# A change to a kernel

A Trainium2 kernel in Tile for eight cores. Each change is traced through the code before it is run; then its result is given, and at the end why.

## The inputs

From the reference program:

~~~python
kernel_name = 'mk_adaln_d2_jaxref_r8_c28d15'
~~~

The reference program's inputs, by name, type and shape, before any split over the cores:

~~~text
L0_attn_x: bfloat16 [16, 256, 128]
L0_attn_Wg: bfloat16 [1, 128]
L0_attn_bg: bfloat16 [1]
L0_attn_Wout: bfloat16 [128, 128]
L0_attn_bout: bfloat16 [128]
L0_ffn_m1: bfloat16 [128, 64]
L0_ffn_m2: bfloat16 [64, 8, 64]
L0_ffn_mb: bfloat16 [8, 64]
L0_ffn_w1: bfloat16 [128, 8, 64]
L0_ffn_w2: bfloat16 [64, 8, 128]
L0_ffn_b2: bfloat16 [128]
L0_c: bfloat16 [16, 128]
L0_wmod: bfloat16 [128, 768]
L1_attn_wq: bfloat16 [1024, 128]
L1_attn_wk: bfloat16 [1024, 128]
L1_attn_wv: bfloat16 [1024, 128]
L1_attn_wo: bfloat16 [128, 1024]
L1_ffn_U1: bfloat16 [128, 32]
L1_ffn_V1: bfloat16 [32, 512]
L1_ffn_b1: bfloat16 [512]
L1_ffn_U2: bfloat16 [512, 32]
L1_ffn_V2: bfloat16 [32, 128]
L1_ffn_b2: bfloat16 [128]
L1_c: bfloat16 [16, 128]
L1_wmod: bfloat16 [128, 768]
~~~

## The kernel

This version passes the check below.

~~~python
import ml_dtypes
import numpy as np
import concourse.bass as bass
import concourse.tile as tile
from concourse import mybir
BF = mybir.dt.bfloat16
F32 = mybir.dt.float32
I32 = mybir.dt.int32
ALU = mybir.AluOpType
AF = mybir.ActivationFunctionType
AX = mybir.AxisListType
NEG = -1.0e30
def input_shard_spec():
    s = ("core_a", "core_b", "hbm")
    return {
        "L0_attn_x": (s, None, None),
        "L0_c": (s, None),
        "L1_c": (s, None),
    }
def _consts():
    r = np.arange(128)
    eye = np.eye(128)
    imod = eye.copy()
    imod[0, :] = 1.0
    row0 = np.zeros((128, 128))
    row0[0, :] = 1.0
    n = r % 64
    o = (n % 8) * 8 + n // 8
    swp = (n // 8) * 8 + (n % 8 + 4) % 8
    src = np.where(r < 64, n, swp)
    dup = (src[:, None] == src[None, :]).astype(np.float64)
    inv = 1.0 / 10000.0 ** (np.arange(0, 64, 2) / 64.0)
    ang = np.arange(256)[None, :] * inv[:, None]
    cos = np.cos(ang)[o % 32]
    sin = np.sin(ang)[o % 32] * np.where(o < 32, 1.0, -1.0)[:, None]
    rope = np.where(r[:, None] < 64, cos, sin)
    tk = np.where(r[:, None] > r[None, :], NEG, 0.0)
    tq = np.where(r[None, :] > r[:, None], NEG, 0.0)
    cst = np.concatenate([eye, imod, row0, dup, rope, tk, tq], axis=1)
    return cst.astype(np.float32).astype(ml_dtypes.bfloat16)
def kernel(tc: tile.TileContext, ins: dict, outs: list) -> None:
    nc = tc.nc
    out = outs[0]
    cst_d = nc.inline_tensor(_consts(), name="cst")
    with (
        tc.sbuf_pool(name="con", bufs=1) as con,
        tc.sbuf_pool(name="wk", bufs=2) as wk,
        tc.psum_pool(name="pa", bufs=2) as pa,
        tc.psum_pool(name="pb", bufs=2) as pb,
        tc.tile_pool(name="dr", bufs=2, space=bass.MemoryType.DRAM) as dr,
    ):
        def mma(dt=F32, n=512):
            return pa.tile([128, n], dt, name="mma", tag="a")
        def mmb(dt=F32, n=512):
            return pb.tile([128, n], dt, name="mmb", tag="b")
        mmx = (mma, mmb)
        stp = {}
        s0_guard = tc.psum_pool(name="ps0", bufs=4)
        stp["s0"] = s0_guard.__enter__()
        def s0(dt=F32, n=512):
            return stp["s0"].tile([128, n], dt, name="s0", tag="s0")
        def st(dt=F32, n=1024):
            return stp["st"].tile([128, n], dt, name="st", tag="st")
        warm = con.tile([128, 1], F32, name="warm")
        nc.vector.memset(warm[:], 0.0)
        x_nat = con.tile([128, 2, 2, 128], BF, name="x_nat")
        cst = con.tile([128, 1024], BF, name="cst_sb")
        wmod = con.tile([128, 2, 768], BF, name="wmod")
        cols = con.tile([128, 5], BF, name="cols")
        cT = con.tile([128, 2, 2], BF, name="cT")
        def xload(b):
            nc.sync.dma_start(
                out=x_nat[:, b, :, :].rearrange("p i d -> p (i d)"),
                in_=ins["L0_attn_x"][b, :, :].rearrange("(p i) d -> p (i d)", i=2),
            )
        xload(0)
        nc.scalar.dma_start(out=cT[:, 0, :], in_=ins["L0_c"][:, :].rearrange("b k -> k b"))
        nc.scalar.dma_start(out=cT[:, 1, :], in_=ins["L1_c"][:, :].rearrange("b k -> k b"))
        xload(1)
        nc.scalar.activation(warm[:], warm[:], AF.Tanh)
        nc.sync.dma_start(out=wmod[:, 0, :], in_=ins["L0_wmod"][:, :])
        nc.sync.dma_start(out=cst[:, 0:128], in_=cst_d[:, 0:128])
        nc.gpsimd.dma_start(out=cols[:, 0:1], in_=ins["L0_attn_Wg"][:, :].rearrange("o d -> d o"))
        nc.gpsimd.dma_start(out=cols[:, 1:2], in_=ins["L0_attn_bg"][:].partition_broadcast(128))
        wout = con.tile([128, 128], BF, name="wout")
        nc.sync.dma_start(out=wout[:], in_=ins["L0_attn_Wout"][:, :])
        m1 = con.tile([128, 64], BF, name="m1")
        nc.sync.dma_start(out=m1[:], in_=ins["L0_ffn_m1"][:, :])
        m2 = con.tile([64, 512], BF, name="m2")
        nc.sync.dma_start(out=m2[:], in_=ins["L0_ffn_m2"][:, :, :].rearrange("l x y -> l (x y)"))
        w1 = con.tile([128, 512], BF, name="w1")
        nc.sync.dma_start(out=w1[:], in_=ins["L0_ffn_w1"][:, :, :].rearrange("l x y -> l (x y)"))
        w2n = con.tile([128, 4, 128], BF, name="w2n")
        for jj in range(2):
            nc.sync.dma_start(out=w2n[jj * 64 : (jj + 1) * 64, :, :], in_=ins["L0_ffn_w2"][:, jj::2, :])
        nc.sync.dma_start(out=wmod[:, 1, :], in_=ins["L1_wmod"][:, :])
        nc.sync.dma_start(out=cst[:, 128:1024], in_=cst_d[:, 128:1024])
        wn = con.tile([128, 3, 8, 128], BF, name="wn")
        for i, k in enumerate(("L1_attn_wq", "L1_attn_wk", "L1_attn_wv")):
            nc.sync.dma_start(out=wn[:, i, :, :], in_=ins[k][:, :].rearrange("(p j) d -> p j d", j=8))
        won = con.tile([128, 1024], BF, name="won")
        nc.sync.dma_start(out=won[:], in_=ins["L1_attn_wo"][:, :])
        ident = cst[:, 0:128]
        imod = cst[:, 128:256]
        row0 = cst[:, 256:384]
        dup = cst[:, 384:512]
        rope = cst[:, 512:768]
        tk = cst[:, 768:896]
        tq = cst[:, 896:1024]
        ident32 = con.tile([128, 128], F32, name="ident32")
        ones = con.tile([128, 128], BF, name="ones")
        mhalf = con.tile([128, 2], F32, name="mhalf")
        nc.vector.memset(mhalf[:], -0.5)
        nc.vector.memset(ones[:], 1.0)
        wrm = con.tile([128, 512], BF, name="wrm")
        nc.vector.memset(wrm[:], 0.0)
        for _ in range(5):
            pwm = s0()
            for _ in range(2):
                nc.tensor.matmul(pwm[:], lhsT=ones[:], rhs=wrm[:], start=True, stop=True)
        vt = {}
        for b in range(2):
            vt[b] = con.tile([128, 2, 16, 65], BF, name="vt%d" % b)
            nc.vector.memset(vt[b][:, :, :, 64:65], 1.0)
        pows = []
        last = {}
        def ln_stats(src_i, tagp):
            mv = wk.tile([128, 2, 2], F32, name="mv", tag="mv" + tagp)
            for i in range(2):
                s6 = wk.tile([128, 6], F32, name="s6", tag="s6" + tagp)
                nc.vector.bn_stats(s6[:], src_i(i))
                nc.vector.bn_aggr(mv[:, i, :], s6[:])
            rs = wk.tile([128, 2], F32, name="rs", tag="rs" + tagp)
            ve = wk.tile([128, 2], F32, name="ve", tag="ve" + tagp)
            last["ve"] = nc.vector.tensor_scalar(ve[:], mv[:, :, 1], 1e-5, None, ALU.add).ins
            pw = nc.gpsimd.tensor_tensor(rs[:], ve[:], mhalf[:], ALU.pow)
            pows.append(pw.ins)
            return mv, rs
        def ln_apply(dst, src_i, mv, rs):
            for i in range(2):
                last["apply"] = nc.vector.tensor_scalar(
                    dst[:, i, :], src_i(i), mv[:, i, 0:1], rs[:, i : i + 1], ALU.subtract, ALU.mult
                ).ins
        th = con.tile([128, 4], F32, name="th")
        cTf = cT[:].rearrange("k l b -> k (l b)")
        nc.scalar.activation(th[:], cTf, AF.Tanh, scale=0.5)
        sil = con.tile([128, 4], F32, name="sil")
        nc.vector.scalar_tensor_tensor(sil[:], th[:], 1.0, cTf, ALU.add, ALU.mult)
        sT = con.tile([128, 2, 4], BF, name="sT")
        nc.vector.tensor_scalar(sT[:, 0, :], sil[:], 0.5, None, ALU.mult)
        nc.vector.scalar_tensor_tensor(sT[:, 1, :], sil[:], 0.5, sT[:, 0, :], ALU.mult, ALU.subtract)
        modT = con.tile([128, 2, 6, 2], F32, name="modT")
        c1 = con.tile([128, 2, 2, 2], F32, name="c1")
        gcol = con.tile([128, 2, 2, 2], F32, name="gcol")
        dg = con.tile([128, 2, 2, 2, 128], BF, name="dg")
        gB = con.tile([128, 2, 2, 128], BF, name="gB")
        def mods(l):
            pmod = mma()
            for j in range(6):
                nc.tensor.matmul(
                    pmod[:, j * 4 : j * 4 + 4].rearrange("d (z b) -> d z b", z=2),
                    lhsT=wmod[:, l, j * 128 : (j + 1) * 128],
                    rhs=sT[:, :, 2 * l : 2 * l + 2],
                    start=(j == 0),
                    stop=True,
                    skip_group_check=True,
                )
            nc.vector.tensor_reduce(
                modT[:, l, :, :], pmod[:, 0:24].rearrange("d (j z b) -> d j b z", z=2, b=2), AX.X, ALU.add
            )
            nc.vector.tensor_scalar(c1[:, l, :, :], modT[:, l, 1::3, :], 1.0, None, ALU.add)
            g = modT[:, l, 2::3, :]
            sg = wk.tile([128, 2, 2], F32, name="sg")
            nc.vector.tensor_scalar(sg[:], g, 0.0, 2.0, ALU.is_ge, ALU.mult)
            ab = wk.tile([128, 2, 2], F32, name="ab")
            nc.vector.scalar_tensor_tensor(ab[:], g, -1.0, g, ALU.mult, ALU.max)
            nc.vector.tensor_scalar(ab[:], ab[:], 0.25, None, ALU.max)
            nc.vector.scalar_tensor_tensor(gcol[:, l, :, :], sg[:], -1.0, ab[:], ALU.add, ALU.mult)
        def diags(l, g):
            for b in range(2):
                nc.vector.tensor_scalar(dg[:, l, g, b, :], ident, gcol[:, l, g, b : b + 1], None, ALU.mult)
            if g == 1:
                pg = mmb()
                nc.tensor.matmul(
                    pg[:, 0:256],
                    lhsT=ones[:],
                    rhs=dg[:, l, 1, :, :].rearrange("k b e -> k (b e)"),
                    start=True,
                    stop=True,
                )
                nc.scalar.copy(gB[:, l, :, :].rearrange("k b e -> k (b e)"), pg[:, 0:256])
        bgh = con.tile([128, 1], F32, name="bgh")
        woutT = con.tile([128, 2, 128], BF, name="woutT")
        M32 = con.tile([128, 512], F32, name="M32")
        w2g = con.tile([128, 2, 4, 128], BF, name="w2g")
        mbB = con.tile([128, 512], BF, name="mbB")
        res0 = {}
        def w_out():
            nc.vector.tensor_scalar(bgh[:], cols[:, 1:2], 0.5, None, ALU.mult)
            diags(0, 0)
            pw = mmb()
            nc.tensor.matmul(
                pw[:, 0:256],
                lhsT=wout[:],
                rhs=dg[:, 0, 0, :, :].rearrange("k b e -> k (b e)"),
                start=True,
                stop=True,
            )
            nc.scalar.activation(woutT[:].rearrange("k b e -> k (b e)"), pw[:, 0:256], AF.Copy, scale=0.5)
            nc.vector.tensor_copy(ident32[:], ident)
        def w_ffn0():
            ptm = mma(BF, 1024)
            nc.tensor.transpose(ptm[0:64, 0:128], m1[:], ident)
            m1T = con.tile([64, 128], BF, name="m1T")
            nc.scalar.copy(m1T[:], ptm[0:64, 0:128])
            pM = mmb()
            nc.tensor.matmul(pM[:], lhsT=m1T[:], rhs=m2[:], start=True, stop=True)
            nc.scalar.copy(M32[:], pM[:])
            diags(0, 1)
        def w_gate():
            for b in range(2):
                nc.vector.tensor_tensor(
                    w2g[:, b, :, :], w2n[:], gB[:, 0, b, :].unsqueeze(1).to_broadcast([128, 4, 128]), ALU.mult
                )
        def l0(b):
            mm = mmx[b]
            mv, rs = ln_stats(lambda i: x_nat[:, b, i, :], "a")
            yield
            xn0 = wk.tile([128, 2, 128], BF, name="xn")
            ln_apply(xn0, lambda i: x_nat[:, b, i, :], mv, rs)
            yield
            pt = mm(BF, 1024)
            for i in range(2):
                nc.tensor.transpose(pt[:, i * 128 : (i + 1) * 128], xn0[:, i, :], ident)
            h0 = wk.tile([128, 256], BF, name="h0")
            nc.scalar.activation(
                h0[:].rearrange("d (p i) -> d i p", i=2),
                pt[:, 0:256].rearrange("d (i p) -> d i p", i=2),
                AF.Identity,
                bias=modT[:, 0, 0, b : b + 1],
                scale=c1[:, 0, 0, b : b + 1],
            )
            pz = mm()
            nc.tensor.matmul(pz[:, 0:256], lhsT=cols[:, 0:1].to_broadcast([128, 128]), rhs=h0[:], start=True, stop=True)
            tg = wk.tile([128, 256], F32, name="tg")
            nc.scalar.activation(tg[:], pz[:, 0:256], AF.Tanh, bias=bgh[:], scale=0.5)
            yield
            ga = wk.tile([128, 256], F32, name="ga")
            nc.vector.tensor_scalar(ga[:], tg[:], -0.5, 0.5, ALU.mult, ALU.add)
            gx = wk.tile([128, 256], F32, name="gx")
            nc.vector.scalar_tensor_tensor(gx[:], tg[:], 1.0, h0[:], ALU.add, ALU.mult)
            H2 = wk.tile([128, 256], BF, name="H2")
            last["scan"] = nc.vector.tensor_tensor_scan(H2[:], ga[:], gx[:], 0.0, ALU.mult, ALU.add).ins
            yield
            px = mm()
            for i in range(2):
                o = px[:, i * 128 : (i + 1) * 128]
                nc.tensor.matmul(o, lhsT=ident, rhs=x_nat[:, b, i, :], start=(i == 0), stop=False, skip_group_check=True)
                nc.tensor.matmul(
                    o,
                    lhsT=cols[:, 2:3].to_broadcast([128, 128]),
                    rhs=dg[:, 0, 0, b, :],
                    start=False,
                    stop=False,
                    skip_group_check=True,
                )
            for i in range(2):
                o = px[:, i * 128 : (i + 1) * 128]
                nc.tensor.matmul(o, lhsT=H2[:, i::2], rhs=woutT[:, b, :], start=False, stop=True, skip_group_check=True)
            x1 = wk.tile([128, 2, 128], F32, name="x1")
            nc.scalar.copy(x1[:].rearrange("p i d -> p (i d)"), px[:, 0:256])
            mv, rs = ln_stats(lambda i: x1[:, i, :], "b")
            yield
            xn1 = wk.tile([128, 2, 128], F32, name="xn1")
            ln_apply(xn1, lambda i: x1[:, i, :], mv, rs)
            pt = mm()
            for i in range(2):
                nc.tensor.transpose(pt[:, i * 128 : (i + 1) * 128], xn1[:, i, :], ident32[:])
            hf = wk.tile([128, 256], F32, name="hf")
            nc.scalar.activation(
                hf[:], pt[:, 0:256], AF.Identity, bias=modT[:, 0, 3, b : b + 1], scale=c1[:, 0, 1, b : b + 1]
            )
            hhi = wk.tile([128, 256], BF, name="hhi")
            last["hhi"] = nc.vector.tensor_copy(hhi[:], hf[:]).ins
            yield
            ams = []
            for i in range(2):
                sl = slice(i * 128, (i + 1) * 128)
                plg = s0()[:]
                pmid = s0()[:]
                nc.tensor.matmul(plg, lhsT=ident, rhs=mbB[:], start=True, stop=False)
                nc.tensor.matmul(plg, lhsT=hf[:, sl], rhs=M32[:], start=False, stop=True)
                nc.tensor.matmul(pmid, lhsT=hhi[:, sl], rhs=w1[:], start=True, stop=True)
                mx = wk.tile([128, 8], F32, name="mx")
                lg3 = plg.rearrange("t (x y) -> t x y", x=8)
                nc.vector.tensor_reduce(mx[:], lg3, AX.X, ALU.max)
                oh = wk.tile([128, 512], BF, name="oh")
                nc.vector.tensor_tensor(
                    oh[:].rearrange("t (x y) -> t x y", x=8),
                    lg3,
                    mx[:].unsqueeze(2).to_broadcast([128, 8, 64]),
                    ALU.is_ge,
                )
                rl = wk.tile([128, 512], BF, name="rl")
                nc.scalar.activation(rl[:], pmid, AF.Relu)
                am = wk.tile([128, 512], BF, name="am")
                (nc.gpsimd if i == 0 else nc.vector).tensor_tensor(am[:], oh[:], rl[:], ALU.mult)
                ams.append(am)
                yield
            pres = mm()
            for i in range(2):
                nc.tensor.matmul(
                    pres[:, i * 128 : (i + 1) * 128],
                    lhsT=cols[:, 3:4].to_broadcast([128, 128]),
                    rhs=dg[:, 0, 1, b, :],
                    start=(i == 0),
                    stop=False,
                    skip_group_check=True,
                )
            for i in range(2):
                am = ams[i]
                pat = mm(BF, 1024)
                for c in range(4):
                    nc.tensor.transpose(pat[:, c * 128 : (c + 1) * 128], am[:, c * 128 : (c + 1) * 128], ident)
                aT = wk.tile([128, 4, 128], BF, name="aT")
                nc.scalar.copy(aT[:].rearrange("f c t -> f (c t)"), pat[:, 0:512])
                for c in range(4):
                    nc.tensor.matmul(
                        pres[:, i * 128 : (i + 1) * 128],
                        lhsT=aT[:, c, :],
                        rhs=w2g[:, b, c, :],
                        start=False,
                        stop=(c == 3),
                        skip_group_check=True,
                    )
                yield
            x2 = con.tile([128, 2, 128], F32, name="x2_%d" % b)
            nc.vector.tensor_tensor(
                x2[:].rearrange("p i d -> p (i d)"), pres[:, 0:256], x1[:].rearrange("p i d -> p (i d)"), ALU.add
            )
            mv, rs = ln_stats(lambda i: x2[:, i, :], "c")
            yield
            xn = wk.tile([128, 2, 128], BF, name="xn2")
            ln_apply(xn, lambda i: x2[:, i, :], mv, rs)
            pt = mm(BF, 1024)
            for i in range(2):
                nc.tensor.transpose(pt[:, i * 128 : (i + 1) * 128], xn[:, i, :], ident)
            h2 = con.tile([128, 256], BF, name="h2_%d" % b)
            nc.scalar.activation(
                h2[:].rearrange("d (p i) -> d i p", i=2),
                pt[:, 0:256].rearrange("d (i p) -> d i p", i=2),
                AF.Identity,
                bias=modT[:, 1, 0, b : b + 1],
                scale=c1[:, 1, 0, b : b + 1],
            )
            res0[b] = (x2, h2)
            yield
        wqk = con.tile([128, 2, 16, 2, 64], BF, name="wqk")
        wvT = con.tile([128, 1024], BF, name="wvT")
        woT = con.tile([128, 8, 2, 128], BF, name="woT")
        w1c = con.tile([128, 512], BF, name="w1c")
        w2c = con.tile([128, 4, 2, 128], BF, name="w2c")
        b1B = con.tile([128, 512], BF, name="b1B")
        def l1_wqkv(i):
            pw3 = s0(BF, 1024)
            for hf in range(2):
                for j in range(hf * 4, hf * 4 + 4):
                    nc.tensor.transpose(pw3[:, j * 128 : (j + 1) * 128], wn[:, i, j, :], ident)
                js = slice(hf * 4, hf * 4 + 4)
                if i < 2:
                    src = pw3[:, hf * 512 : hf * 512 + 512].rearrange("d (j h r) -> d h j r", j=4, r=8)
                    for v in range(2):
                        dst = wqk[:, i, :, v, :].rearrange("d h (j r) -> d h j r", j=8)[:, :, js, :]
                        nc.scalar.copy(dst, src)
                else:
                    nc.scalar.copy(
                        wvT[:].rearrange("d (p j) -> d p j", j=8)[:, :, js],
                        pw3[:, hf * 512 : hf * 512 + 512].rearrange("d (j p) -> d p j", j=4),
                    )
        def l1_wo(q):
            pw4 = s0()
            for j in range(2):
                nc.tensor.matmul(
                    pw4[:, j * 256 : (j + 1) * 256],
                    lhsT=won[:, (q * 2 + j) * 128 : (q * 2 + j + 1) * 128],
                    rhs=dg[:, 1, 0, :, :].rearrange("k b e -> k (b e)"),
                    start=(j == 0),
                    stop=True,
                    skip_group_check=True,
                )
            nc.scalar.copy(woT[:, q * 2 : q * 2 + 2, :, :].rearrange("k j b e -> k (j b e)"), pw4[:])
        u1 = con.tile([128, 32], BF, name="u1")
        v1 = con.tile([32, 512], BF, name="v1")
        u2 = con.tile([128, 4, 32], BF, name="u2")
        v2 = con.tile([32, 128], BF, name="v2")
        def l1_loads():
            nc.sync.dma_start(out=u1[:], in_=ins["L1_ffn_U1"][:, :])
            nc.sync.dma_start(out=v1[:], in_=ins["L1_ffn_V1"][:, :])
            nc.sync.dma_start(out=u2[:], in_=ins["L1_ffn_U2"][:, :].rearrange("(c p) r -> p c r", p=128))
            nc.sync.dma_start(out=v2[:], in_=ins["L1_ffn_V2"][:, :])
            nc.gpsimd.dma_start(out=cols[:, 4:5], in_=ins["L1_ffn_b2"][:].unsqueeze(1))
            nc.gpsimd.dma_start(out=b1B[:], in_=ins["L1_ffn_b1"][:].partition_broadcast(128))
        uT = con.tile([32, 640], BF, name="uT")
        v2g = con.tile([32, 2, 128], BF, name="v2g")
        def wf_a():
            pu = s0(BF, 1024)
            nc.tensor.transpose(pu[0:32, 0:128], u1[:], ident)
            for c in range(4):
                nc.tensor.transpose(pu[0:32, 128 + c * 128 : 256 + c * 128], u2[:, c, :], ident)
            nc.vector.tensor_copy(uT[:], pu[0:32, 0:640])
            nc.vector.tensor_tensor(
                v2g[:], v2[:].unsqueeze(1).to_broadcast([32, 2, 128]), gB[0:32, 1, :, :], ALU.mult
            )
        def wf_b():
            pw1 = s0()
            nc.tensor.matmul(pw1[:], lhsT=uT[:, 0:128], rhs=v1[:], start=True, stop=True)
            nc.scalar.copy(w1c[:], pw1[:])
        def wf_c(q):
            pw2 = s0()
            for c in range(2):
                nc.tensor.matmul(
                    pw2[:, c * 256 : (c + 1) * 256],
                    lhsT=uT[:, 128 + (q * 2 + c) * 128 : 256 + (q * 2 + c) * 128],
                    rhs=v2g[:].rearrange("r b e -> r (b e)"),
                    start=(c == 0),
                    stop=True,
                    skip_group_check=True,
                )
            nc.scalar.copy(w2c[:, q * 2 : q * 2 + 2, :, :].rearrange("k j b e -> k (j b e)"), pw2[:])
        rcl = con.tile([128, 2, 8, 4], F32, name="rcl")
        qst, kd = {}, {}
        for b in range(2):
            qst[b] = con.tile([128, 16, 256], BF, name="qst%d" % b)
            kd[b] = con.tile([128, 16, 256], BF, name="kd%d" % b)
        ropb = rope.unsqueeze(1).to_broadcast([128, 2, 256])
        kps = {}
        def proj(b, j):
            h2 = res0[b][1]
            for w in range(2):
                pd = mma()
                for u in range(2):
                    nc.tensor.matmul(
                        pd[:, u * 256 : (u + 1) * 256],
                        lhsT=wqk[:, w, 2 * j + u, :, :].rearrange("d v o -> d (v o)"),
                        rhs=h2[:],
                        start=(u == 0),
                        stop=True,
                        skip_group_check=True,
                    )
                pd3 = pd[:].rearrange("p (u t) -> p u t", u=2)
                if w == 0:
                    nc.vector.tensor_tensor(qst[b][:, 2 * j : 2 * j + 2, :], pd3, ropb, ALU.mult)
                else:
                    kp = wk.tile([128, 2, 256], BF, name="kp", bufs=3)
                    nc.vector.tensor_tensor(kp[:], pd3, ropb, ALU.mult)
                    kps[b, j] = kp
            if j < 4:
                kt, hf2 = j % 2, j // 2
                pv = mmb()
                nc.tensor.matmul(
                    pv[:],
                    lhsT=h2[:, kt * 128 : (kt + 1) * 128],
                    rhs=wvT[:, hf2 * 512 : (hf2 + 1) * 512],
                    start=True,
                    stop=True,
                )
                nc.scalar.copy(
                    vt[b][:, kt, hf2 * 8 : hf2 * 8 + 8, 0:64], pv[:].rearrange("t (h d) -> t h d", d=64)
                )
        def kdup(b, j):
            pk = mmb()
            nc.tensor.matmul(
                pk[:], lhsT=dup, rhs=kps.pop((b, j))[:].rearrange("p u t -> p (u t)"), start=True, stop=True
            )
            nc.scalar.copy(kd[b][:, 2 * j : 2 * j + 2, :].rearrange("p u t -> p (u t)"), pk[:])
        def max_pass(b, mt):
            nc.vector.memset(mt[:, :, 128:256], 0.0)
            nc.vector.tensor_copy(mt[:, :, 0:128], tk.unsqueeze(1).to_broadcast([128, 16, 128]))
            nc.vector.tensor_copy(mt[:, :, 256:384], tk.unsqueeze(1).to_broadcast([128, 16, 128]))
            mneg = wk.tile([128, 2, 16], BF, name="mneg")
            for j in range(8):
                for t in range(2):
                    p1 = mma()
                    p1v = p1[:].rearrange("q (h k) -> q h k", h=2)
                    for h in range(2):
                        nc.tensor.matmul(
                            p1v[:, h, 0 : 128 * (t + 1)],
                            lhsT=qst[b][:, 2 * j + h, t * 128 : (t + 1) * 128],
                            rhs=kd[b][:, 2 * j + h, 0 : 128 * (t + 1)],
                            start=(h == 0),
                            stop=False,
                            skip_group_check=True,
                        )
                    nc.tensor.matmul(
                        p1v[:, :, 128 * t : 128 * (t + 1)],
                        lhsT=ident,
                        rhs=tq.unsqueeze(1).to_broadcast([128, 2, 128]),
                        start=False,
                        stop=True,
                        skip_group_check=True,
                    )
                    nc.vector.tensor_reduce(
                        mneg[:, t, j * 2 : j * 2 + 2], p1v[:, :, 0 : 128 * (t + 1)], AX.X, ALU.max, negate=True
                    )
            pmt = mma(BF, 1024)
            nc.tensor.transpose(pmt[0:32, 0:128], mneg[:].rearrange("q t h -> q (t h)"), ident)
            mrow = wk.tile([32, 128], BF, name="mrow")
            nc.vector.tensor_copy(mrow[:], pmt[0:32, 0:128])
            md = dr.tile([32, 128], BF, name="md")
            nc.sync.dma_start(out=md[:], in_=mrow[:])
            nc.sync.dma_start(out=mt[0:1, :, 0:128], in_=md[0:16, :].unsqueeze(0))
            nc.sync.dma_start(out=mt[0:1, :, 128:256], in_=md[16:32, :].unsqueeze(0))
            nc.sync.dma_start(out=mt[0:1, :, 256:384], in_=md[16:32, :].unsqueeze(0))
        pes, ons, oTs = {}, {}, {}
        def smax(b, j, mt=None):
            ps = st()
            psA = ps[:, 0:512].rearrange("k (s h q) -> k h s q", s=2, h=2)
            psB = ps[:, 512:768].rearrange("k (h q) -> k h q", h=2)
            hs = slice(2 * j, 2 * j + 2)
            if mt is not None:
                nc.tensor.matmul(
                    psA,
                    lhsT=imod,
                    rhs=mt[:, hs, 0:256].rearrange("k h (s q) -> k h s q", s=2),
                    start=True,
                    stop=False,
                    skip_group_check=True,
                )
                nc.tensor.matmul(
                    psB, lhsT=imod, rhs=mt[:, hs, 256:384], start=True, stop=False, skip_group_check=True
                )
            for h in range(2):
                first = mt is None and h == 0
                nc.tensor.matmul(
                    psA[:, h, :, :],
                    lhsT=kd[b][:, 2 * j + h, 0:128],
                    rhs=qst[b][:, 2 * j + h, :].rearrange("k (s q) -> k s q", s=2),
                    start=first,
                    stop=True,
                    skip_group_check=True,
                )
                nc.tensor.matmul(
                    psB[:, h, :],
                    lhsT=kd[b][:, 2 * j + h, 128:256],
                    rhs=qst[b][:, 2 * j + h, 128:256],
                    start=first,
                    stop=True,
                    skip_group_check=True,
                )
            pe = wk.tile([128, 768], BF, name="pe", bufs=4)
            pes[b, j] = pe
            last["exp"] = nc.scalar.activation(pe[:], ps[:, 0:768], AF.Exp, scale=0.125).ins
            dgv = pe[:].rearrange("k (g c) -> k g c", g=3)[:, 0::2, :].rearrange("k g (h q) -> k g h q", h=2)
            nc.gpsimd.affine_select(
                out=dgv,
                in_=dgv,
                pattern=[[0, 2], [0, 2], [1, 128]],
                compare_op=ALU.is_ge,
                fill=0.0,
                base=0,
                channel_multiplier=-1,
            )
        def pvm(b, j):
            if j == 0:
                ons[b] = wk.tile([128, 2, 1024], BF, name="on")
                oTs[b] = wk.tile([128, 8, 256], BF, name="oT")
            on, oT, pe = ons[b], oTs[b], pes.pop((b, j))
            pv = mmb()
            for h in range(2):
                hh = 2 * j + h
                o0 = pv[:, (h * 2) * 65 : (h * 2) * 65 + 65]
                o1 = pv[:, (h * 2 + 1) * 65 : (h * 2 + 1) * 65 + 65]
                for k, (o, lo, kt) in enumerate(
                    (
                        (o0, h * 128, 0),
                        (o1, 256 + h * 128, 0),
                        (o1, 512 + h * 128, 1),
                    )
                ):
                    nc.tensor.matmul(
                        o,
                        lhsT=pe[:, lo : lo + 128],
                        rhs=vt[b][:, kt, hh, :],
                        start=(h == 0 and k == 0),
                        stop=(k != 1),
                        skip_group_check=True,
                    )
            pvv = pv[:, 0:260].rearrange("q (h t e) -> q t h e", h=2, t=2)
            rc = rcl[:, b, j, :].rearrange("q (t h) -> q t h", t=2)
            nc.vector.reciprocal(rc, pvv[:, :, :, 64])
            nc.vector.tensor_tensor(
                on[:, :, j * 128 : (j + 1) * 128].rearrange("q t (h d) -> q t h d", h=2),
                pvv[:, :, :, 0:64],
                rc.unsqueeze(3).to_broadcast([128, 2, 2, 64]),
                ALU.mult,
            )
        def otr(b, j, eng):
            on, oT = ons[b], oTs[b]
            pot = mmb(BF, 1024)
            for jj in range(2):
                for t in range(2):
                    c = (j - 1 + jj) * 128
                    nc.tensor.transpose(
                        pot[:, jj * 256 + t * 128 : jj * 256 + t * 128 + 128], on[:, t, c : c + 128], ident
                    )
            dst = oT[:, j - 1 : j + 1, :].rearrange("d j q -> d (j q)")
            if eng == 0:
                nc.scalar.copy(dst, pot[:, 0:512])
            else:
                nc.vector.tensor_copy(dst, pot[:, 0:512])
        res1 = {}
        def post(b):
            x2, oT = res0[b][0], oTs[b]
            px3 = mma()
            for j in range(8):
                for i in range(2):
                    nc.tensor.matmul(
                        px3[:, i * 128 : (i + 1) * 128],
                        lhsT=oT[:, j, i::2],
                        rhs=woT[:, j, b, :],
                        start=(j == 0 and i == 0),
                        stop=(j == 7),
                        skip_group_check=True,
                    )
            x3 = wk.tile([128, 2, 128], F32, name="x3")
            nc.vector.tensor_tensor(
                x3[:].rearrange("p i d -> p (i d)"), px3[:, 0:256], x2[:].rearrange("p i d -> p (i d)"), ALU.add
            )
            mv, rs = ln_stats(lambda i: x3[:, i, :], "d")
            yield
            xn = wk.tile([128, 2, 128], BF, name="xn3")
            ln_apply(xn, lambda i: x3[:, i, :], mv, rs)
            pt = mma(BF, 1024)
            for i in range(2):
                nc.tensor.transpose(pt[:, i * 128 : (i + 1) * 128], xn[:, i, :], ident)
            h3 = wk.tile([128, 256], BF, name="h3")
            nc.vector.tensor_scalar(
                h3[:], pt[:, 0:256], c1[:, 1, 1, b : b + 1], modT[:, 1, 3, b : b + 1], ALU.mult, ALU.add
            )
            res1[b] = (x3, h3)
            yield
        fin = con.tile([128, 2, 256], BF, name="fin")
        def l1_f(b, x3, h3):
            pg1 = st()
            gl = wk.tile([128, 4, 256], BF, name="gl")
            for c in range(4):
                nc.tensor.matmul(
                    pg1[:, c * 256 : (c + 1) * 256],
                    lhsT=b1B[:, c * 128 : (c + 1) * 128],
                    rhs=row0[:, 0:1].to_broadcast([128, 256]),
                    start=(c % 2 == 0),
                    stop=False,
                    skip_group_check=True,
                )
            for c in range(4):
                nc.tensor.matmul(
                    pg1[:, c * 256 : (c + 1) * 256],
                    lhsT=w1c[:, c * 128 : (c + 1) * 128],
                    rhs=h3[:],
                    start=False,
                    stop=True,
                    skip_group_check=True,
                )
            with tc.issue_after(last["exp"]):
                for u in range(2):
                    nc.scalar.activation(
                        gl[:, 2 * u : 2 * u + 2, :].rearrange("f c t -> f (c t)"),
                        pg1[:, u * 512 : (u + 1) * 512],
                        AF.Gelu_apprx_tanh,
                    )
            px4 = mma()
            for i in range(2):
                nc.tensor.matmul(
                    px4[:, i * 128 : (i + 1) * 128],
                    lhsT=cols[:, 4:5].to_broadcast([128, 128]),
                    rhs=dg[:, 1, 1, b, :],
                    start=(i == 0),
                    stop=False,
                    skip_group_check=True,
                )
            for c in range(4):
                for i in range(2):
                    nc.tensor.matmul(
                        px4[:, i * 128 : (i + 1) * 128],
                        lhsT=gl[:, c, i * 128 : (i + 1) * 128],
                        rhs=w2c[:, c, b, :],
                        start=False,
                        stop=(c == 3),
                        skip_group_check=True,
                    )
            nc.vector.tensor_tensor(
                fin[:, b, :], px4[:, 0:256], x3[:].rearrange("p i d -> p (i d)"), ALU.add
            )
        gens = [l0(0), l0(1)]
        def step():
            for g in gens:
                next(g)
        step()
        mods(0)
        with tc.issue_after(pows[1]):
            nc.gpsimd.dma_start(out=cols[:, 2:3], in_=ins["L0_attn_bout"][:].unsqueeze(1))
            nc.gpsimd.dma_start(
                out=mbB[:], in_=ins["L0_ffn_mb"][:, :].rearrange("x y -> (x y)").partition_broadcast(128)
            )
            nc.gpsimd.dma_start(out=cols[:, 3:4], in_=ins["L0_ffn_b2"][:].unsqueeze(1))
            l1_loads()
        step()
        with tc.issue_after(last["apply"]):
            w_out()
        step()
        step()
        with tc.issue_after(last["scan"]):
            w_ffn0()
        step()
        with tc.issue_after(last["ve"]):
            w_gate()
        for i in range(3):
            l1_wqkv(i)
        step()
        with tc.issue_after(last["hhi"]):
            mods(1)
            diags(1, 0)
            diags(1, 1)
        for k in range(6):
            step()
        for q in range(4):
            l1_wo(q)
        wf_a()
        wf_b()
        for q in range(2):
            wf_c(q)
        s0_guard.__exit__(None, None, None)
        st_guard = tc.psum_pool(name="pst", bufs=2)
        stp["st"] = st_guard.__enter__()
        seq = [(b, j) for b in range(2) for j in range(8)]
        fill = {}
        pg0 = post(0)
        fill[11] = [lambda: next(pg0)]
        fill[12] = [lambda: next(pg0)]
        for g in range(-3, 20):
            if g + 3 < 16:
                proj(*seq[g + 3])
            if 0 <= g + 2 < 16:
                kdup(*seq[g + 2])
            if 0 <= g < 16:
                smax(*seq[g])
            if 0 <= g - 2 < 16:
                pvm(*seq[g - 2])
            if 0 <= g - 3 < 16 and g % 2 == 0:
                otr(*seq[g - 3], int(g == 18))
            for f in fill.get(g, ()):
                f()
        for _ in post(1):
            pass
        rfl = rcl[:].rearrange("q b j m -> q (b j m)")
        rmn = con.tile([128, 2], F32, name="rmn")
        nc.vector.tensor_reduce(rmn[:, 0:1], rfl, AX.X, ALU.min)
        nc.vector.tensor_reduce(rmn[:, 1:2], rfl, AX.X, ALU.max)
        rok = con.tile([128, 2], BF, name="rok")
        nc.vector.tensor_scalar(rok[:, 0:1], rmn[:, 0:1], 1e-20, None, ALU.is_ge)
        nc.vector.scalar_tensor_tensor(rok[:, 1:2], rmn[:, 1:2], 1e20, rok[:, 0:1], ALU.is_le, ALU.mult)
        pfl = mmb()
        nc.tensor.matmul(pfl[:, 0:2], lhsT=ones[:], rhs=rok[:], start=True, stop=True)
        flag = con.tile([128, 1], I32, name="flag")
        nc.vector.tensor_scalar(flag[:], pfl[:, 1:2], 127.5, None, ALU.is_ge)
        l1_f(0, *res1[0])
        l1_f(1, *res1[1])
        fv = nc.values_load(flag[0:1, 0:1], min_val=0, max_val=1)
        with tc.If(fv == 0):
            mt = con.tile([128, 16, 384], BF, name="mt")
            for b in range(2):
                max_pass(b, mt)
                for j in range(8):
                    smax(b, j, mt)
                    pvm(b, j)
                    if j % 2 == 1:
                        otr(b, j, 0)
                for _ in post(b):
                    pass
                l1_f(b, *res1[b])
        every = con.tile([128, 8, 512], BF, name="every")
        with tc.collective(replica_groups=[list(range(8))], shared_outs=[every[:]], sems=1) as cc:
            (recv,) = cc.sems
            cc.remote_dma_broadcast_einops(
                every[:], fin[:].rearrange("p b f -> p (b f)"), remote_sem=recv, repeat="R p f -> S p R f"
            )
            cc.wait_inc(recv, 16, acquire=[every[:]])
        for b in range(2):
            eng = nc.sync if b == 0 else nc.scalar
            eng.dma_start(
                out=out[:, :, :].rearrange("(r c) (p i) d -> c p r (i d)", c=2, i=2)[b],
                in_=every[:, :, b * 256 : (b + 1) * 256],
            )
        st_guard.__exit__(None, None, None)
~~~

## The check

Each version is built for the chip and then run in the instruction-level simulator with its race detector on. The run must end, and the outputs must be finite and agree with the reference within bounds. A version can fail by a data race, a semaphore race, a deadlock, NaN or inf, wrong values, a read of memory that it has not written, or a refusal by the build. The simulator fills memory that was never written with NaN and refuses most reads of bytes that still belong to an earlier tile. Tile gives a tile its slot at its first write; tiles of one tag take their slots in the order in which the code first writes them, while other ready work may be reordered; a deadlock over slots is found when the kernel is built.

## Change 1, to the kernel above

~~~diff
--- before.py
+++ after.py
@@ -55,7 +55,9 @@
             return pb.tile([128, n], dt, name="mmb", tag="b")
         mmx = (mma, mmb)
         stp = {}
-        s0_guard = tc.psum_pool(name="ps0", bufs=4)
+        wm_guard = tc.psum_pool(name="pwm", bufs=1)
+        wmp = wm_guard.__enter__()
+        s0_guard = tc.psum_pool(name="ps0", bufs=3)
         stp["s0"] = s0_guard.__enter__()
         def s0(dt=F32, n=512):
             return stp["s0"].tile([128, n], dt, name="s0", tag="s0")
@@ -114,10 +116,17 @@
         nc.vector.memset(ones[:], 1.0)
         wrm = con.tile([128, 512], BF, name="wrm")
         nc.vector.memset(wrm[:], 0.0)
-        for _ in range(5):
-            pwm = s0()
-            for _ in range(2):
-                nc.tensor.matmul(pwm[:], lhsT=ones[:], rhs=wrm[:], start=True, stop=True)
+        pwm = wmp.tile([128, 512], F32, name="pwm")
+        def spin(n, after=None, width=512):
+            def go():
+                for _ in range(n):
+                    nc.tensor.matmul(pwm[:, 0:width], lhsT=ones[:], rhs=wrm[:, 0:width], start=True, stop=True)
+            if after is None:
+                go()
+            else:
+                with tc.issue_after(after):
+                    go()
+        spin(13)
         vt = {}
         for b in range(2):
             vt[b] = con.tile([128, 2, 16, 65], BF, name="vt%d" % b)
@@ -157,14 +166,14 @@
         def mods(l):
             pmod = mma()
             for j in range(6):
-                nc.tensor.matmul(
+                last["pe"] = nc.tensor.matmul(
                     pmod[:, j * 4 : j * 4 + 4].rearrange("d (z b) -> d z b", z=2),
                     lhsT=wmod[:, l, j * 128 : (j + 1) * 128],
                     rhs=sT[:, :, 2 * l : 2 * l + 2],
                     start=(j == 0),
                     stop=True,
                     skip_group_check=True,
-                )
+                ).ins
             nc.vector.tensor_reduce(
                 modT[:, l, :, :], pmod[:, 0:24].rearrange("d (j z b) -> d j b z", z=2, b=2), AX.X, ALU.add
             )
@@ -209,14 +218,13 @@
             nc.scalar.activation(woutT[:].rearrange("k b e -> k (b e)"), pw[:, 0:256], AF.Copy, scale=0.5)
             nc.vector.tensor_copy(ident32[:], ident)
         def w_ffn0():
-            ptm = mma(BF, 1024)
+            ptm = s0(BF, 1024)
             nc.tensor.transpose(ptm[0:64, 0:128], m1[:], ident)
             m1T = con.tile([64, 128], BF, name="m1T")
             nc.scalar.copy(m1T[:], ptm[0:64, 0:128])
-            pM = mmb()
+            pM = s0()
             nc.tensor.matmul(pM[:], lhsT=m1T[:], rhs=m2[:], start=True, stop=True)
             nc.scalar.copy(M32[:], pM[:])
-            diags(0, 1)
         def w_gate():
             for b in range(2):
                 nc.vector.tensor_tensor(
@@ -231,7 +239,7 @@
             yield
             pt = mm(BF, 1024)
             for i in range(2):
-                nc.tensor.transpose(pt[:, i * 128 : (i + 1) * 128], xn0[:, i, :], ident)
+                last["pe"] = nc.tensor.transpose(pt[:, i * 128 : (i + 1) * 128], xn0[:, i, :], ident).ins
             h0 = wk.tile([128, 256], BF, name="h0")
             nc.scalar.activation(
                 h0[:].rearrange("d (p i) -> d i p", i=2),
@@ -241,7 +249,9 @@
                 scale=c1[:, 0, 0, b : b + 1],
             )
             pz = mm()
-            nc.tensor.matmul(pz[:, 0:256], lhsT=cols[:, 0:1].to_broadcast([128, 128]), rhs=h0[:], start=True, stop=True)
+            last["pz"] = nc.tensor.matmul(
+                pz[:, 0:256], lhsT=cols[:, 0:1].to_broadcast([128, 128]), rhs=h0[:], start=True, stop=True
+            ).ins
             tg = wk.tile([128, 256], F32, name="tg")
             nc.scalar.activation(tg[:], pz[:, 0:256], AF.Tanh, bias=bgh[:], scale=0.5)
             yield
@@ -454,19 +464,17 @@
                     kp = wk.tile([128, 2, 256], BF, name="kp", bufs=3)
                     nc.vector.tensor_tensor(kp[:], pd3, ropb, ALU.mult)
                     kps[b, j] = kp
-            if j < 4:
-                kt, hf2 = j % 2, j // 2
-                pv = mmb()
-                nc.tensor.matmul(
-                    pv[:],
-                    lhsT=h2[:, kt * 128 : (kt + 1) * 128],
-                    rhs=wvT[:, hf2 * 512 : (hf2 + 1) * 512],
-                    start=True,
-                    stop=True,
-                )
-                nc.scalar.copy(
-                    vt[b][:, kt, hf2 * 8 : hf2 * 8 + 8, 0:64], pv[:].rearrange("t (h d) -> t h d", d=64)
-                )
+        def vproj(b, kt, hf2):
+            h2 = res0[b][1]
+            pv = mmb()
+            nc.tensor.matmul(
+                pv[:],
+                lhsT=h2[:, kt * 128 : (kt + 1) * 128],
+                rhs=wvT[:, hf2 * 512 : (hf2 + 1) * 512],
+                start=True,
+                stop=True,
+            )
+            nc.scalar.copy(vt[b][:, kt, hf2 * 8 : hf2 * 8 + 8, 0:64], pv[:].rearrange("t (h d) -> t h d", d=64))
         def kdup(b, j):
             pk = mmb()
             nc.tensor.matmul(
@@ -661,13 +669,12 @@
                     stop=True,
                     skip_group_check=True,
                 )
-            with tc.issue_after(last["exp"]):
-                for u in range(2):
-                    nc.scalar.activation(
-                        gl[:, 2 * u : 2 * u + 2, :].rearrange("f c t -> f (c t)"),
-                        pg1[:, u * 512 : (u + 1) * 512],
-                        AF.Gelu_apprx_tanh,
-                    )
+            for u in range(2):
+                nc.scalar.activation(
+                    gl[:, 2 * u : 2 * u + 2, :].rearrange("f c t -> f (c t)"),
+                    pg1[:, u * 512 : (u + 1) * 512],
+                    AF.Gelu_apprx_tanh,
+                )
             px4 = mma()
             for i in range(2):
                 nc.tensor.matmul(
@@ -696,7 +703,10 @@
             for g in gens:
                 next(g)
         step()
-        mods(0)
+        next(gens[0])
+        with tc.issue_after(last["apply"]):
+            mods(0)
+        spin(4, last["pe"])
         with tc.issue_after(pows[1]):
             nc.gpsimd.dma_start(out=cols[:, 2:3], in_=ins["L0_attn_bout"][:].unsqueeze(1))
             nc.gpsimd.dma_start(
@@ -704,15 +714,18 @@
             )
             nc.gpsimd.dma_start(out=cols[:, 3:4], in_=ins["L0_ffn_b2"][:].unsqueeze(1))
             l1_loads()
-        step()
+        next(gens[1])
+        next(gens[0])
         with tc.issue_after(last["apply"]):
             w_out()
+        next(gens[1])
+        spin(2, last["pe"])
+        w_ffn0()
         step()
-        step()
-        with tc.issue_after(last["scan"]):
-            w_ffn0()
+        spin(2, last["pz"])
         step()
         with tc.issue_after(last["ve"]):
+            diags(0, 1)
             w_gate()
         for i in range(3):
             l1_wqkv(i)
@@ -730,13 +743,16 @@
         for q in range(2):
             wf_c(q)
         s0_guard.__exit__(None, None, None)
+        wm_guard.__exit__(None, None, None)
         st_guard = tc.psum_pool(name="pst", bufs=2)
         stp["st"] = st_guard.__enter__()
         seq = [(b, j) for b in range(2) for j in range(8)]
         fill = {}
-        pg0 = post(0)
-        fill[11] = [lambda: next(pg0)]
-        fill[12] = [lambda: next(pg0)]
+        pg = [post(0), post(1)]
+        for k, g in enumerate((0, 1, 2, 3, 5, 6, 7, 8)):
+            fill[g] = [lambda k=k: vproj(k // 4, k % 2, (k // 2) % 2)]
+        fill[11] = [lambda: next(pg[0])]
+        fill[12] = [lambda: next(pg[0])]
         for g in range(-3, 20):
             if g + 3 < 16:
                 proj(*seq[g + 3])
@@ -750,45 +766,53 @@
                 otr(*seq[g - 3], int(g == 18))
             for f in fill.get(g, ()):
                 f()
-        for _ in post(1):
-            pass
-        rfl = rcl[:].rearrange("q b j m -> q (b j m)")
-        rmn = con.tile([128, 2], F32, name="rmn")
-        nc.vector.tensor_reduce(rmn[:, 0:1], rfl, AX.X, ALU.min)
-        nc.vector.tensor_reduce(rmn[:, 1:2], rfl, AX.X, ALU.max)
-        rok = con.tile([128, 2], BF, name="rok")
-        nc.vector.tensor_scalar(rok[:, 0:1], rmn[:, 0:1], 1e-20, None, ALU.is_ge)
-        nc.vector.scalar_tensor_tensor(rok[:, 1:2], rmn[:, 1:2], 1e20, rok[:, 0:1], ALU.is_le, ALU.mult)
-        pfl = mmb()
-        nc.tensor.matmul(pfl[:, 0:2], lhsT=ones[:], rhs=rok[:], start=True, stop=True)
-        flag = con.tile([128, 1], I32, name="flag")
-        nc.vector.tensor_scalar(flag[:], pfl[:, 1:2], 127.5, None, ALU.is_ge)
+        mt = con.tile([128, 16, 384], BF, name="mt")
+        def flag(b):
+            rfl = rcl[:, b, :, :].rearrange("q j m -> q (j m)")
+            rmn = con.tile([128, 2], F32, name="rmn%d" % b)
+            nc.vector.tensor_reduce(rmn[:, 0:1], rfl, AX.X, ALU.min)
+            nc.vector.tensor_reduce(rmn[:, 1:2], rfl, AX.X, ALU.max)
+            rok = con.tile([128, 2], BF, name="rok%d" % b)
+            nc.vector.tensor_scalar(rok[:, 0:1], rmn[:, 0:1], 1e-20, None, ALU.is_ge)
+            nc.vector.scalar_tensor_tensor(rok[:, 1:2], rmn[:, 1:2], 1e20, rok[:, 0:1], ALU.is_le, ALU.mult)
+            pfl = mmb()
+            nc.tensor.matmul(pfl[:, 0:2], lhsT=ones[:], rhs=rok[:], start=True, stop=True)
+            fl = con.tile([128, 1], I32, name="flag%d" % b)
+            nc.vector.tensor_scalar(fl[:], pfl[:, 1:2], 127.5, None, ALU.is_ge)
+            return fl
+        def redo(b):
+            max_pass(b, mt)
+            for j in range(8):
+                smax(b, j, mt)
+                pvm(b, j)
+                if j % 2 == 1:
+                    otr(b, j, 0)
+            for _ in post(b):
+                pass
+        every = con.tile([128, 2, 8, 256], BF, name="every")
+        def gather(b):
+            with tc.collective(replica_groups=[list(range(8))], shared_outs=[every[:, b, :, :]], sems=1) as cc:
+                (recv,) = cc.sems
+                cc.remote_dma_broadcast_einops(
+                    every[:, b, :, :], fin[:, b, :], remote_sem=recv, repeat="R p f -> S p R f"
+                )
+                cc.wait_inc(recv, 16, acquire=[every[:, b, :, :]])
+            nc.sync.dma_start(
+                out=out[:, :, :].rearrange("(r c) (p i) d -> c p r (i d)", c=2, i=2)[b],
+                in_=every[:, b, :, :],
+            )
+        fva = nc.values_load(flag(0)[0:1, 0:1], min_val=0, max_val=1)
+        with tc.If(fva == 0):
+            redo(0)
+        next(pg[1])
         l1_f(0, *res1[0])
+        gather(0)
+        next(pg[1])
+        flb = flag(1)
         l1_f(1, *res1[1])
-        fv = nc.values_load(flag[0:1, 0:1], min_val=0, max_val=1)
-        with tc.If(fv == 0):
-            mt = con.tile([128, 16, 384], BF, name="mt")
-            for b in range(2):
-                max_pass(b, mt)
-                for j in range(8):
-                    smax(b, j, mt)
-                    pvm(b, j)
-                    if j % 2 == 1:
-                        otr(b, j, 0)
-                for _ in post(b):
-                    pass
-                l1_f(b, *res1[b])
-        every = con.tile([128, 8, 512], BF, name="every")
-        with tc.collective(replica_groups=[list(range(8))], shared_outs=[every[:]], sems=1) as cc:
-            (recv,) = cc.sems
-            cc.remote_dma_broadcast_einops(
-                every[:], fin[:].rearrange("p b f -> p (b f)"), remote_sem=recv, repeat="R p f -> S p R f"
-            )
-            cc.wait_inc(recv, 16, acquire=[every[:]])
-        for b in range(2):
-            eng = nc.sync if b == 0 else nc.scalar
-            eng.dma_start(
-                out=out[:, :, :].rearrange("(r c) (p i) d -> c p r (i d)", c=2, i=2)[b],
-                in_=every[:, :, b * 256 : (b + 1) * 256],
-            )
+        fvb = nc.values_load(flb[0:1, 0:1], min_val=0, max_val=1)
+        with tc.If(fvb == 0):
+            redo(1)
+            l1_f(1, *res1[1])
+        gather(1)
         st_guard.__exit__(None, None, None)
~~~

### Trace

1. Hunks in order.
 - Pools: `pwm` with one bank is entered, and `ps0` goes from four buffers to three.
 - Warm-up: the loop over `s0()` tiles becomes `spin(n, after, width)` on one fixed PSUM tile, with a first call of 13 matmuls.
 - `mods` and the xn0 transposes record `last["pe"]`, and the pz matmul records `last["pz"]`.
 - `w_ffn0` takes its PSUM from tag s0 and loses `diags(0, 1)`.
 - The V projection leaves `proj` and becomes `vproj(b, kt, hf2)` on tag b.
 - `l1_f` loses `issue_after(last["exp"])`.
 - The driver advances `gens[0]` and `gens[1]` separately around `mods(0)`, `w_out()` and `w_ffn0()`, and `diags(0, 1)` moves before `w_gate()`.
 - `wm_guard` exits after `s0_guard`.
 - The fill table gains eight `vproj` entries, and `post(1)` becomes `pg[1]`.
 - The tail has one flag, one `If`, one `redo` and one gather per batch. `every` becomes [128, 2, 8, 256].

2. PSUM space. pa has 2 banks, pb 2, pwm 1 and ps0 3, which is 8 banks of 2 KiB. Later `pst` has two tiles of 4 KiB, which is 4 banks, after ps0 and pwm have given back 4. Exits run in reverse order of entry. The PSUM page gives 8 banks per partition, so the sum closes exactly.

3. `spin`. It reads `ones` and `wrm`, both set by memset before the first call. Each matmul has `start=True` into its own bank and nothing reads the result. All writers are on TensorE, so no second engine meets that bank. It closes.

4. `w_ffn0` on tag s0. `ptm` is [128, 1024] bf16, 2 KiB, and `pM` is 512 fp32, 2 KiB. Three slots serve them, each released after its ScalarE copy. `ident`, `m1` and `m2` are loaded by earlier DMAs. M32 is first read in the expert stage, traced later. `diags(0, 1)` writes `gB[:, 0]` ahead of `w_gate()`, which reads it. These close.

5. Driver order by hand. The stages of `l0` are: first `next`, `ln_stats`; second, `ln_apply`; third, transposes, `h0`, `pz`, then `nc.scalar.activation(tg[:], pz[:, 0:256], AF.Tanh, bias=bgh[:], scale=0.5)`.
 - `step()` gives stage 1 for both. `pows` then has two entries, so `pows[1]` exists.
 - `next(gens[0])` gives stage 2 for batch 0.
 - `mods(0)` writes modT and c1, and the DMAs follow.
 - `next(gens[1])` gives stage 2 for batch 1.
 - `next(gens[0])` gives stage 3 for batch 0.
 - `w_out()` comes only now.
 Question: does stage 3 read anything that `w_out` makes? `h0` reads modT and c1, which `mods(0)` has written. `tg` reads `bgh`, and the only writer of `bgh` is `nc.vector.tensor_scalar(bgh[:], cols[:, 1:2], 0.5, None, ALU.mult)`, the first line of `w_out`.

6. Following that. In the old driver, two `step()` calls and then `w_out()` preceded the third `step()`, so the write was traced first. Now the read of `bgh` for batch 0 is traced before any write. Tile derives its dependencies from the access history, so the later write can be ordered only after this read. No other line writes `bgh`, and its hunk neighbours are untouched. The read therefore meets bytes that nothing has written, and the tile does not even have a slot, since its slot comes at its first write. Batch 1 runs stage 3 after `w_out()` and is sound.

7. `vproj`. k=0..3 at g=0,1,2,3 give batch 0: (kt0,hf0), (kt1,hf0), (kt0,hf1), (kt1,hf1). `pvm(0, 0)` at g=2 reads heads 0 and 1, kt 0 and 1, written at g=0 and 1. `pvm(0, 4)` at g=6 reads head 8, written at g=2 and 3. k=4..7 at g=5,6,7,8 give batch 1, and `pvm(1, 0)` is at g=10. The column of ones was set at the start. The lambda binds `k=k`. Keys 11 and 12 do not collide with these. It closes.

8. `post(0)` at g=11 and 12. `otr(0, 7)` comes at g=10, so oT for batch 0 is complete. `next(pg[0])` twice reaches `res1[b] = (x3, h3)`. It closes.

9. The tail, batch 0. `fva` is loaded, then `with tc.If(fva == 0): redo(0)`. While tracing, Python runs `redo(0)` in full, and its `post(0)` makes fresh tiles x3 and h3 and assigns `res1[0]`. Outside the `If` stands `l1_f(0, *res1[0])`. Question: which tiles does it read? It reads the tiles of the redo, whose only writers are inside the conditional block. With good flags the branch is skipped. x3 has `bufs=2`: the first `post(0)` took one slot and the redo's tile takes the other, which nothing has filled when the branch is not taken. h3 is the same. So `l1_f(0)` would read unwritten bytes on the ordinary path. The old code kept `l1_f` inside the `If` and shared only `fin`. This is a second, independent fault of the same kind.

10. The tail, batch 1. `next(pg[1])` twice surrounds `gather(0)` and sets `res1[1]`. `l1_f(1)` runs before its `If`, and the redo with its own `l1_f(1)` stays inside, so `fin[:, 1]` is written either way. It closes.

11. Gathers. Each has its own semaphore from `sems=1`, waits for 16 and acquires its half of `every`. `fin[:, b, :]` is written by `l1_f(b)` beforehand. `every[:, b, :, :]` is [128, 8, 256], and the output view per c is p, r, 256, which agrees. `every` keeps 8 KiB per partition and `mt` keeps 12 KiB. How the collective handles two rounds is not in the printed lines.

12. Dropping `issue_after(last["exp"])` moves Gelu only in schedule; the data dependence through pg1 stays.

13. Weighing. Step 6 is met first, early in layer 0, and holds on every schedule, since no order can put the write before a read traced earlier. Step 9 would follow much later and is also certain when the flag is good. Both are reads of memory that was never written. NaN would be the further effect, and a builder complaint about a tile without a slot is possible, but it would be naming the same unwritten read. The forecast is a failure by the read of `bgh` before its write.

Verdict before the run: it reads memory that it has not written, or goes out of bounds (chance of passing: 3 in 100).

### Result

The version read memory that it had not written, or went out of bounds.

~~~text
concourse.bass_interp.WorkerFailure: Worker process crashed during simulation: 1 (exit code 1), 2 (exit code 1), 3 (exit code 1), 4 (exit code 1), 5 (exit code 1), 6 (exit code 1), 7 (exit code 1), 8 (exit code 1)
Worker 1 raised RuntimeError: Attempt to read data for sbuf tensor bgh_186 (id: 33) accessed memory that's uninitialized
(The other workers' errors are in this exception's `raised`, and on stderr.)
~~~

## Trying a fix

Step 6 found this: `bgh_186` is the tile that batch 0's Tanh reads before `w_out()` writes it. The write must precede the first `next(gens[0])` into stage 3. Step 9's slip is mended too: `post` keeps one pair `x3`, `h3` per batch, which `redo` rewrites.

~~~diff
--- before.py
+++ after.py
@@ -206,5 +206,4 @@
         res0 = {}
         def w_out():
-            nc.vector.tensor_scalar(bgh[:], cols[:, 1:2], 0.5, None, ALU.mult)
             diags(0, 0)
             pw = mmb()
@@ -631,5 +630,10 @@
                         skip_group_check=True,
                     )
-            x3 = wk.tile([128, 2, 128], F32, name="x3")
+            if b not in res1:
+                res1[b] = (
+                    con.tile([128, 2, 128], F32, name="x3_%d" % b),
+                    con.tile([128, 256], BF, name="h3_%d" % b),
+                )
+            x3, h3 = res1[b]
             nc.vector.tensor_tensor(
                 x3[:].rearrange("p i d -> p (i d)"), px3[:, 0:256], x2[:].rearrange("p i d -> p (i d)"), ALU.add
@@ -642,5 +646,4 @@
             for i in range(2):
                 nc.tensor.transpose(pt[:, i * 128 : (i + 1) * 128], xn[:, i, :], ident)
-            h3 = wk.tile([128, 256], BF, name="h3")
             nc.vector.tensor_scalar(
                 h3[:], pt[:, 0:256], c1[:, 1, 1, b : b + 1], modT[:, 1, 3, b : b + 1], ALU.mult, ALU.add
@@ -716,4 +719,5 @@
             l1_loads()
         next(gens[1])
+        nc.vector.tensor_scalar(bgh[:], cols[:, 1:2], 0.5, None, ALU.mult)
         next(gens[0])
         with tc.issue_after(last["apply"]):
~~~

`bgh` is now written before either batch reads it. Both paths of batch 0 leave their result in the tiles that `l1_f(0)` reads, filled by the first `post(0)`. SBUF use stays level: two pairs of 1.5 KiB per partition move from `wk` to `con`. The main risk is what the first fault hid: two collectives on halves of `every`, or `mt` and other tiles written in two separate conditional blocks. The build already accepted those, so passing is likelier than not. Chance of passing: 80 in 100.

The patched version passed the check.

The run confirms that the patched version passes; it was not run on a chip. The patch cures the `bgh` fault and keeps the split driver and the per-batch tail. It gives up the rotation of `x3` and `h3` over two `wk` slots. Another place for the first mend is any point after the DMA into `cols[:, 1:2]` and the `con.tile` that makes `bgh`, and before that `next(gens[0])`; for the second, `l1_f(0)` before its `If` and again inside it, as for batch 1. Neither alternative was run. The `x3`/`h3` hunks were not tested alone and are not proven necessary.

## Why change 1 failed

Tile orders accesses by the order in which the code issues them, so a write issued after a read can only be made to follow it. In the passing kernel, `w_out()` stood after two `step()` calls and before the third, and that placement protected the gate's bias.

A chip would be harmed too: ScalarE would add whatever bytes lie in `bgh` as the bias of batch 0's gate (not run).

The trace in hindsight. Steps 5 and 6 decided it, and they hold. Recounts agree: 2 + 2 + 1 + 3 = 8 PSUM banks, `every` 2 × 8 × 256 × 2 bytes = 8 KiB, `mt` 16 × 384 × 2 bytes = 12 KiB.

Step 6 remarked that the tile has no slot, and step 13 held a refusal by the build possible. The build succeeded, and the read of `bgh_186` failed in simulation.

Step 9's second fault is absent from the patched version, where `redo(0)` rewrites the tiles that the unconditional `post(0)` filled. That the failing version would have met it is not run. Step 11's "waits for 16" is loose: `cc.wait_inc` as called here only declares the count and itself holds no engine, and this core's later accesses of the acquired half of `every` wait for it. Step 11 left the collective open; the patched version passes with its two gathers.

To carry over. When generator stages are advanced separately around a setup helper, list every tile that each stage reads and check that its writer is issued before that particular advance. When a helper called under a conditional rebinds a Python dictionary entry, check which tiles the code after the join receives.
